# Reordering the LoRA-B split in the ScalarE and VectorE prologues and the last pair's transpose and expert matmuls on TensorE

A Trainium2 kernel in raw Bass, reviewed for correctness before it was run.

## The reference

~~~python
import numpy as np
import jax
import jax.numpy as jnp
def _softmax(x, axis=-1):
    return jax.nn.softmax(x, axis=axis)
def _gelu(x):
    return jax.nn.gelu(x, approximate=True)
def _silu(x):
    return jax.nn.silu(x)
def _sigmoid(x):
    return jax.nn.sigmoid(x)
def _layernorm(x, axis=-1, eps=1e-05):
    m = jnp.mean(x, axis=axis, keepdims=True)
    v = jnp.var(x, axis=axis, keepdims=True)
    return (x - m) / jnp.sqrt(v + eps)
def _scatter_add(tgt, idx, src, axis=0):
    return tgt.at[idx].add(src)
def _segment_sum(src, seg, n):
    return jax.ops.segment_sum(src, seg, n)
kernel_name = 'mk_adaln_ffn_d1_seqx_r4_e3015e'
def setup_inputs(seed: int=0):
    np.random.seed(seed)
    _w = jnp.asarray
    def _rec_inputs():
        import jax
        import jax.numpy as jnp
        _rk = jax.random.key(seed)
        x = -7.109e-05 + 0.9999 * jax.random.normal(jax.random.fold_in(_rk, 1), (64, 64, 1024), jnp.float32)
        _lenS = 64 - jax.random.randint(jax.random.fold_in(_rk, 7), (64,), 0, max(1, 64 // 4) + 1, jnp.int32)
        _lenS2 = 64 - jax.random.randint(jax.random.fold_in(_rk, 8), (64,), 0, max(1, 64 // 4) + 1, jnp.int32)
        itok_B_0_15 = jax.random.randint(jax.random.fold_in(_rk, 11), (64,), 0, 16, jnp.int32)
        return (x, itok_B_0_15)
    x, itok_B_0_15 = _rec_inputs()
    def _L0_cond_setup():
        import jax, jax.numpy as jnp
        import numpy as np
        NUM_CONDITIONS = 16
        IN_CH = 64
        OUT_CH = 64
        B = 64
        T = 1024
        key = jax.random.key(seed)
        k_x, k_w, k_c = jax.random.split(key, 3)
        x = jax.random.normal(k_x, (B, IN_CH, T), dtype=jnp.float32)
        bound = float(np.sqrt(6.0 / IN_CH))
        weights = jax.random.uniform(k_w, (NUM_CONDITIONS, IN_CH, OUT_CH), dtype=jnp.float32, minval=-bound, maxval=bound)
        condition = jax.random.randint(k_c, (B,), 0, NUM_CONDITIONS, dtype=jnp.int64)
        return {'x': x, 'weights': weights, 'condition': condition}
    _L0_cond_all = _L0_cond_setup()
    _L0_cond_in = {k: v for k, v in _L0_cond_all.items() if k in ('weights',)}
    del _L0_cond_all
    def _L0_ffn_setup():
        import jax, jax.numpy as jnp
        import numpy as np
        B, S, D_IN, D_OUT = (2, 512, 1024, 1024)
        E, K, R = (8, 2, 16)
        SCALING = 32.0 / 16.0
        key = jax.random.key(seed)
        ks = jax.random.split(key, 6)
        x = jax.random.normal(ks[0], (B, S, D_IN), dtype=jnp.float32)
        gate_w = jax.random.normal(ks[1], (E, D_IN), dtype=jnp.float32) * 0.02
        base_w = jax.random.normal(ks[2], (D_OUT, D_IN), dtype=jnp.float32) * 0.02
        base_b = jax.random.normal(ks[3], (D_OUT,), dtype=jnp.float32) * 0.02
        lora_A = jax.random.normal(ks[4], (E, R, D_IN), dtype=jnp.float32) * 0.02
        lora_B = jax.random.normal(ks[5], (E, D_OUT, R), dtype=jnp.float32) * 0.02
        return {'x': x, 'gate_w': gate_w, 'base_w': base_w, 'base_b': base_b, 'lora_A': lora_A, 'lora_B': lora_B}
    _L0_ffn_all = _L0_ffn_setup()
    _L0_ffn_in = {k: v for k, v in _L0_ffn_all.items() if k in ('gate_w', 'base_w', 'base_b', 'lora_A', 'lora_B')}
    del _L0_ffn_all
    return {'x': x, 'itok_B_0_15': itok_B_0_15, 'L0_cond_weights': _L0_cond_in['weights'], 'L0_ffn_gate_w': _L0_ffn_in['gate_w'], 'L0_ffn_base_w': _L0_ffn_in['base_w'], 'L0_ffn_base_b': _L0_ffn_in['base_b'], 'L0_ffn_lora_A': _L0_ffn_in['lora_A'], 'L0_ffn_lora_B': _L0_ffn_in['lora_B']}
def reference(x, itok_B_0_15, L0_cond_weights, L0_ffn_gate_w, L0_ffn_base_w, L0_ffn_base_b, L0_ffn_lora_A, L0_ffn_lora_B):
    import jax
    import jax.numpy as jnp
    def _L0_cond_ref(x, weights, condition):
        import jax, jax.numpy as jnp
        import numpy as np
        NUM_CONDITIONS = 16
        IN_CH = 64
        OUT_CH = 64
        B = 64
        T = 1024
        W = weights[condition]
        return jnp.einsum('bct,bcd->bdt', x, W)
    def _L0_ffn_ref(x, gate_w, base_w, base_b, lora_A, lora_B):
        import jax, jax.numpy as jnp
        import numpy as np
        B, S, D_IN, D_OUT = (2, 512, 1024, 1024)
        E, K, R = (8, 2, 16)
        SCALING = 32.0 / 16.0
        gate_logits = jnp.einsum('bsd,ed->bse', x, gate_w)
        weights, selected = jax.lax.top_k(gate_logits, K)
        weights = jax.nn.softmax(weights.astype(jnp.float32), axis=2).astype(x.dtype)
        result = jnp.einsum('bsd,od->bso', x, base_w) + base_b
        w_full = jnp.sum(jax.nn.one_hot(selected, E, dtype=x.dtype) * weights[..., None], axis=2)
        low = jnp.einsum('bsd,erd->ebsr', x, lora_A)
        lora_out = jnp.einsum('ebsr,eor,bse->bso', low, lora_B, w_full)
        result = result + SCALING * lora_out
        return result
    x = x + _L0_ffn_ref(_L0_cond_ref(x, L0_cond_weights, itok_B_0_15), L0_ffn_gate_w, L0_ffn_base_w, L0_ffn_base_b, L0_ffn_lora_A, L0_ffn_lora_B)
    return x
_drawn_inputs = setup_inputs
def setup_inputs(seed=0):
    import zlib
    import numpy as np
    out = dict(_drawn_inputs(seed))
    spreads = {}
    factors = {'L0_ffn_base_b': 4.057}
    for name, (base, spread) in spreads.items():
        noise = np.random.default_rng([zlib.crc32(name.encode()), seed]).standard_normal(out[name].shape)
        drawn = base * np.exp(spread * noise) if base else spread * noise
        out[name] = jnp.asarray(drawn.astype(out[name].dtype))
    for name, factor in factors.items():
        out[name] = (out[name] * factor).astype(out[name].dtype)
    return out
~~~

## The kernel before

This version passed the check below.

~~~python
from contextlib import ExitStack
import concourse.bass as bass
from concourse import mybir
ALU = mybir.AluOpType
ACT = mybir.ActivationFunctionType
F32 = mybir.dt.float32
F32R = mybir.dt.float32r
I32 = mybir.dt.int32
U32 = mybir.dt.uint32
AX_X = mybir.AxisListType.X
P = 128
TOP_K = 2
SCALING = 32.0 / 16.0
def adaln_ffn_kernel(
    nc: bass.Bass,
    x: bass.AP,
    condition: bass.AP,
    cond_w: bass.AP,
    proj_w: bass.AP,
    lora_b: bass.AP,
    base_b: bass.AP,
    out: bass.AP,
):
    B, CH, T = x.shape
    O = out.shape[2]
    ER = lora_b.shape[0]
    N = proj_w.shape[1]
    NE = N - O - ER
    RANK = ER // NE
    KT = T // P
    CONDITIONS = cond_w.shape[1] // CH
    PAIRS = B * CH // P
    HALF_K = KT // 2
    assert 2 * CH == P and ER == P and KT % 2 == 0 and PAIRS % 2 == 0 and O % 8 == 0
    BW = (N + 2) // 3 + (N + 2) // 3 % 2
    BANKS = [(0, BW), (BW, 2 * BW), (2 * BW, N)]
    TAIL = O - 2 * BW
    RANKS = (TAIL, TAIL + ER)
    GATES = (TAIL + ER, TAIL + ER + NE)
    STAGES = 4
    x_pairs = x.rearrange("(n two) c t -> n (two c) t", two=2)
    out_pairs = out.rearrange("(n two) c o -> n (two c) o", two=2)
    with ExitStack() as ctx:
        def sb(name, shape, dt):
            return ctx.enter_context(nc.sbuf_tensor(name, shape, dt))
        def sem(name):
            return ctx.enter_context(nc.semaphore(name))
        w_raw = sb("w_raw", [P, STAGES, N], F32)
        w_hi = sb("w_hi", [P, KT, N], F32R)
        w_lo = sb("w_lo", [P, KT, N], F32R)
        lb_raw = sb("lb_raw", [P, O], F32)
        lb_hi = sb("lb_hi", [P, O], F32R)
        lb_lo = sb("lb_lo", [P, O], F32R)
        bias = sb("bias", [P, O], F32)
        cw = sb("cw", [P, cond_w.shape[1]], F32)
        cond_sb = sb("cond_sb", [1, B], I32)
        ident = sb("ident", [P, P], F32)
        earlier = sb("earlier", [P, NE, NE], F32)
        x_sb = sb("x_sb", [P, 2, T], F32)
        w_pair = sb("w_pair", [P, 2, P], F32)
        y_hi = sb("y_hi", [P, 2, KT, P], F32R)
        y_lo = sb("y_lo", [P, 2, KT, P], F32R)
        res = sb("res", [P, 2, O], F32)
        logits_sb = sb("logits_sb", [P, NE], F32)
        top = sb("top", [P, 1], F32)
        below = sb("below", [P, NE], F32)
        exps = sb("exps", [P, NE], F32)
        greater = sb("greater", [P, NE, NE], F32)
        ties = sb("ties", [P, NE, NE], F32)
        rank = sb("rank", [P, NE], F32)
        chosen = sb("chosen", [P, NE], F32)
        sum_exps = sb("sum_exps", [P, 1], F32)
        scale = sb("scale", [P, 1], F32)
        gate = sb("gate", [P, NE], F32)
        low = sb("low", [P, ER], F32)
        lowT_hi = sb("lowT_hi", [P, P], F32R)
        lowT_lo = sb("lowT_lo", [P, P], F32R)
        acc = ctx.enter_context(nc.psum_tensor("acc", [P, 2, 3, 512], F32))
        mixed = ctx.enter_context(nc.psum_tensor("mixed", [P, 2, 512], F32))
        cond_in = sem("cond_in")
        cw_in = sem("cw_in")
        w_in = [sem(f"w_in{i}") for i in range(STAGES)]
        lb_in = sem("lb_in")
        bias_in = sem("bias_in")
        w_hi_ready = sem("w_hi_ready")
        w_ready = sem("w_ready")
        lb_hi_ready = sem("lb_hi_ready")
        lb_ready = sem("lb_ready")
        w_pair_zero = sem("w_pair_zero")
        ident_zero = sem("ident_zero")
        consts_ready = sem("consts_ready")
        x_in = [sem("x_in0"), sem("x_in1")]
        stored = [sem("stored0"), sem("stored1")]
        sel_ready = sem("sel_ready")
        mix_done = sem("mix_done")
        y_hi_ready = sem("y_hi_ready")
        y_ready = sem("y_ready")
        proj_done = sem("proj_done")
        logits_ready = sem("logits_ready")
        top_ready = sem("top_ready")
        below_ready = sem("below_ready")
        exp_ready = sem("exp_ready")
        compared = sem("compared")
        ties_ready = sem("ties_ready")
        ahead_ready = sem("ahead_ready")
        rank_ready = sem("rank_ready")
        chosen_ready = sem("chosen_ready")
        sum_exps_ready = sem("sum_exps_ready")
        scale_ready = sem("scale_ready")
        gate_ready = sem("gate_ready")
        low_ready = sem("low_ready")
        lowT_done = sem("lowT_done")
        lowT_hi_ready = sem("lowT_hi_ready")
        lowT_ready = sem("lowT_ready")
        lora_done = sem("lora_done")
        sum_ready = sem("sum_ready")
        res_ready = sem("res_ready")
        block = ctx.enter_context(nc.Block())
        LOOPS = (PAIRS - 4) // 2
        @block.sync
        def _(sp):
            sp.dma_start(cond_sb[:, :], condition).then_inc(cond_in, 16)
            for half in range(2):
                sp.dma_start(cw[half * CH:(half + 1) * CH, :], cond_w).then_inc(cw_in, 16)
            def load_x(j, c):
                sp.dma_start(x_sb[:, c % 2, :], x_pairs[2 * j + c]).then_inc(x_in[c % 2], 16)
            load_x(0, 0)
            for k in range(KT):
                if k >= STAGES:
                    sp.wait_ge(w_hi_ready, k - STAGES + 1)
                    sp.wait_ge(w_ready, k - STAGES + 1)
                sp.dma_start(w_raw[:, k % STAGES, :], proj_w[k * P:(k + 1) * P, :]).then_inc(w_in[k % STAGES], 16)
                if k == 2:
                    load_x(0, 1)
            sp.dma_start(bias[:, :], base_b.partition_broadcast(P)).then_inc(bias_in, 16)
            sp.dma_start(lb_raw[:, :], lora_b).then_inc(lb_in, 16)
            def step(j, c, first=False, last=False):
                s = 2 * j + c
                if not last:
                    mixed_halves = 2 * s + 2 if type(j) is int else sp.snap(2 * s + 2)
                    sp.wait_ge(sum_ready, s + 1)
                    sp.wait_ge(mix_done, mixed_halves)
                    load_x(j, c + 2)
                if not first:
                    store(j, c - 1)
            def store(j, c):
                sp.wait_ge(res_ready, 2 * j + c + 1)
                sp.dma_start(out_pairs[2 * j + c], res[:, c % 2, :]).then_inc(stored[c % 2], 16)
            step(0, 0, first=True)
            step(0, 1)
            with sp.Fori(0, LOOPS) as j:
                for u in (2, 3):
                    step(j, u)
            for s in (PAIRS - 2, PAIRS - 1):
                step(0, s, last=True)
            last = PAIRS - 1
            sp.wait_ge(res_ready, PAIRS)
            sp.dma_start(out_pairs[last, :, 0:BW], res[:, last % 2, 0:BW]).then_inc(stored[last % 2], 16)
            sp.dma_start(out_pairs[last, :, 2 * BW:O], res[:, last % 2, 2 * BW:O]).then_inc(stored[last % 2], 16)
            sp.wait_ge(res_ready, PAIRS + 1)
            sp.dma_start(out_pairs[last, :, BW:2 * BW], res[:, last % 2, BW:2 * BW]).then_inc(stored[last % 2], 16)
            sp.wait_ge(stored[0], 16 * (PAIRS // 2))
            sp.wait_ge(stored[1], 16 * (PAIRS // 2 + 2))
        @block.gpsimd
        def _(pool):
            nc.gpsimd.memset(w_pair[:, :, :], 0.0).then_inc(w_pair_zero, 1)
            nc.gpsimd.memset(ident[:, :], 0.0).then_inc(ident_zero, 1)
            nc.gpsimd.memset(earlier[:, :, :], 0.0).then_inc(ident_zero, 1)
            pool.wait_ge(ident_zero, 2)
            for e in range(1, NE):
                nc.gpsimd.memset(earlier[:, e, 0:e], 1.0).then_inc(consts_ready, 1)
            nc.gpsimd.affine_select(out=ident[:, :], in_=ident[:, :], compare_op=ALU.not_equal, fill=1.0, base=0,
                                    pattern=[[-1, P]], channel_multiplier=1).then_inc(consts_ready, 1)
            def select(j, c):
                if c >= 2:
                    pool.wait_ge(mix_done, 2 * (2 * j + c) - 2)
                pool.wait_ge(sum_ready, 2 * j + c - 1) if c >= 2 else pool.wait_ge(consts_ready, NE)
                for b in range(2):
                    if b == 1 or c == 1:
                        pool.wait_ge(sel_ready, 2 * (2 * j + c) + b)
                    half = slice(b * CH, (b + 1) * CH)
                    cond = pool.value_load(cond_sb[0:1, bass.ds(4 * j + 2 * c + b, 1)], min_val=0,
                                           max_val=CONDITIONS - 1)
                    nc.gpsimd.tensor_copy(w_pair[half, c % 2, half], cw[half, bass.ds(cond * CH, CH)]) \
                        .then_inc(sel_ready, 1)
            def add_bias(j, c):
                if c >= 2:
                    pool.wait_ge(stored[c % 2], 16 * (j + c // 2))
                pool.wait_ge(x_in[c % 2], 16 * (j + c // 2 + 1))
                pool.wait_ge(sel_ready, 2 * min(PAIRS, 2 * j + c + 2) if type(j) is int else 2 * (2 * j + c + 2))
                nc.gpsimd.tensor_tensor(res[:, c % 2, :], x_sb[:, c % 2, :], bias[:, :], ALU.add).then_inc(sum_ready, 1)
            pool.wait_ge(cond_in, 16)
            pool.wait_ge(cw_in, 32)
            pool.wait_ge(w_pair_zero, 1)
            select(0, 0)
            select(0, 1)
            pool.wait_ge(bias_in, 16)
            add_bias(0, 0)
            select(0, 2)
            add_bias(0, 1)
            select(0, 3)
            with pool.Fori(0, LOOPS) as j:
                for u in (2, 3):
                    add_bias(j, u)
                    select(j, u + 2)
            add_bias(0, PAIRS - 2)
            add_bias(0, PAIRS - 1)
        @block.scalar
        def _(act):
            def y_high(j, c, h):
                if c >= 2:
                    act.wait_ge(proj_done, 2 * j + c - 1)
                act.wait_ge(mix_done, 2 * (2 * j + c) + h + 1)
                nc.scalar.copy(y_hi[:, c % 2, h * HALF_K:(h + 1) * HALF_K, :],
                               mixed[:, h, :].rearrange("p (k m) -> p k m", m=P)).then_inc(y_hi_ready, 1)
            def gate_exp(j, c):
                act.wait_ge(below_ready, 2 * j + c + 1)
                nc.scalar.activation(exps[:, :], below[:, :], ACT.Exp).then_inc(exp_ready, 1)
            def lowT_high(j, c):
                act.wait_ge(lowT_done, 2 * j + c + 1)
                if c >= 1:
                    act.wait_ge(lora_done, 2 * j + c)
                nc.scalar.copy(lowT_hi[:, :], mixed[:, 0, 0:P]).then_inc(lowT_hi_ready, 1)
            for k in range(KT):
                if k == 0:
                    y_high(0, 0, 0)
                if k == 1:
                    y_high(0, 0, 1)
                act.wait_ge(w_in[k % STAGES], 16 * (k // STAGES + 1))
                nc.scalar.copy(w_hi[:, k, :], w_raw[:, k % STAGES, :]).then_inc(w_hi_ready, 1)
            act.wait_ge(lb_in, 16)
            nc.scalar.copy(lb_hi[:, :], lb_raw[:, :]).then_inc(lb_hi_ready, 1)
            def step(j, c, first=False, last=False):
                if not first:
                    gate_exp(j, c - 1)
                    lowT_high(j, c - 1)
                if not last:
                    y_high(j, c + 1, 0)
                    y_high(j, c + 1, 1)
            step(0, 0, first=True)
            step(0, 1)
            with act.Fori(0, LOOPS) as j:
                for u in (2, 3):
                    step(j, u)
            step(0, PAIRS - 2)
            step(0, PAIRS - 1, last=True)
            gate_exp(0, PAIRS - 1)
            lowT_high(0, PAIRS - 1)
        @block.vector
        def _(dve):
            def y_low(j, c, h):
                dve.wait_ge(y_hi_ready, 2 * (2 * j + c) + h + 1)
                ks = slice(h * HALF_K, (h + 1) * HALF_K)
                nc.vector.tensor_tensor(y_lo[:, c % 2, ks, :], mixed[:, h, :].rearrange("p (k m) -> p k m", m=P),
                                        y_hi[:, c % 2, ks, :].bitcast(F32), ALU.subtract).then_inc(y_ready, 1)
            def gating(j, c):
                n = 2 * j + c + 1
                logits = logits_sb[:, :]
                here = logits.unsqueeze(2).broadcast_to([P, NE, NE])
                other = logits.unsqueeze(1).broadcast_to([P, NE, NE])
                dve.wait_ge(proj_done, n)
                nc.vector.tensor_copy(logits_sb[:, :], acc[:, c % 2, 2, GATES[0]:GATES[1]]).then_inc(logits_ready, 1)
                dve.wait_ge(logits_ready, n)
                nc.vector.reduce_max(top[:, :], logits, AX_X).then_inc(top_ready, 1)
                nc.vector.tensor_tensor(ties[:, :, :], other, here, ALU.is_equal).then_inc(compared, 1)
                dve.wait_ge(top_ready, n)
                nc.vector.tensor_scalar(below[:, :], logits, top[:, :], None, ALU.subtract).then_inc(below_ready, 1)
                nc.vector.tensor_tensor(greater[:, :, :], other, here, ALU.is_gt).then_inc(compared, 1)
                dve.wait_ge(compared, 2 * n)
                nc.vector.tensor_tensor(ties[:, :, :], ties[:, :, :], earlier[:, :, :], ALU.mult) \
                    .then_inc(ties_ready, 1)
                dve.wait_ge(ties_ready, n)
                nc.vector.tensor_tensor(greater[:, :, :], greater[:, :, :], ties[:, :, :], ALU.add) \
                    .then_inc(ahead_ready, 1)
                dve.wait_ge(ahead_ready, n)
                nc.vector.reduce_sum(rank[:, :], greater[:, :, :], AX_X).then_inc(rank_ready, 1)
                dve.wait_ge(rank_ready, n)
                dve.wait_ge(exp_ready, n)
                nc.vector.scalar_tensor_tensor(out=chosen[:, :], in0=rank[:, :], scalar=float(TOP_K), in1=exps[:, :],
                                               op0=ALU.is_lt, op1=ALU.mult).then_inc(chosen_ready, 1)
                dve.wait_ge(chosen_ready, n)
                nc.vector.reduce_sum(sum_exps[:, :], chosen[:, :], AX_X).then_inc(sum_exps_ready, 1)
                dve.wait_ge(sum_exps_ready, n)
                nc.vector.reciprocal(scale[:, :], sum_exps[:, :]).then_inc(scale_ready, 1)
                dve.wait_ge(scale_ready, n)
                nc.vector.tensor_scalar(gate[:, :], chosen[:, :], scale[:, :], SCALING, ALU.mult, ALU.mult) \
                    .then_inc(gate_ready, 1)
                dve.wait_ge(gate_ready, n)
                if c >= 1:
                    dve.wait_ge(lowT_done, n - 1)
                nc.vector.tensor_tensor(low[:, :].rearrange("p (e r) -> p e r", r=RANK),
                                        acc[:, c % 2, 2, RANKS[0]:RANKS[1]].rearrange("p (e r) -> p e r", r=RANK),
                                        gate[:, :].unsqueeze(2).broadcast_to([P, NE, RANK]), ALU.mult) \
                    .then_inc(low_ready, 1)
            def lowT_low(j, c):
                n = 2 * j + c + 1
                dve.wait_ge(lowT_hi_ready, n)
                nc.vector.tensor_tensor(lowT_lo[:, :], mixed[:, 0, 0:P], lowT_hi[:, :].bitcast(F32), ALU.subtract) \
                    .then_inc(lowT_ready, 1)
            def finish(j, c):
                n = 2 * j + c + 1
                dve.wait_ge(lora_done, n)
                dve.wait_ge(sum_ready, n)
                add_bank(c, slice(0, 2))
                add_bank(c, 2).then_inc(res_ready, 1)
            def add_bank(c, b):
                if type(b) is slice:
                    part = res[:, c % 2, 0:2 * BW].rearrange("p (b m) -> p b m", b=2)
                    return nc.vector.tensor_tensor(part, acc[:, c % 2, b, 0:BW], part, ALU.add)
                lo, hi = BANKS[b][0], min(BANKS[b][1], O)
                part = res[:, c % 2, lo:hi]
                return nc.vector.tensor_tensor(part, acc[:, c % 2, b, 0:hi - lo], part, ALU.add)
            for k in range(KT):
                if k == 0:
                    y_low(0, 0, 0)
                if k == 1:
                    y_low(0, 0, 1)
                dve.wait_ge(w_hi_ready, k + 1)
                nc.vector.tensor_tensor(w_lo[:, k, :], w_raw[:, k % STAGES, :], w_hi[:, k, :].bitcast(F32),
                                        ALU.subtract).then_inc(w_ready, 1)
            dve.wait_ge(lb_hi_ready, 1)
            nc.vector.tensor_tensor(lb_lo[:, :], lb_raw[:, :], lb_hi[:, :].bitcast(F32), ALU.subtract) \
                .then_inc(lb_ready, 1)
            dve.wait_ge(consts_ready, NE)
            def step(j, c, first=False, last=False):
                if not first:
                    gating(j, c - 1)
                    lowT_low(j, c - 1)
                if not last:
                    y_low(j, c + 1, 0)
                    y_low(j, c + 1, 1)
                if not first:
                    finish(j, c - 1)
            step(0, 0, first=True)
            step(0, 1)
            with dve.Fori(0, LOOPS) as j:
                for u in (2, 3):
                    step(j, u)
            step(0, PAIRS - 2)
            step(0, PAIRS - 1, last=True)
            gating(0, PAIRS - 1)
            lowT_low(0, PAIRS - 1)
            dve.wait_ge(lora_done, PAIRS)
            dve.wait_ge(sum_ready, PAIRS)
            add_bank(PAIRS - 1, 2)
            add_bank(PAIRS - 1, 0).then_inc(res_ready, 1)
            dve.wait_ge(lora_done, PAIRS + 1)
            add_bank(PAIRS - 1, 1).then_inc(res_ready, 1)
        @block.tensor
        def _(pe):
            PRODUCTS = [(y_hi, w_hi), (y_hi, w_lo), (y_lo, w_hi)]
            def project(c, k, b, product):
                y_part, w_part = PRODUCTS[product]
                lo, hi = BANKS[b]
                return nc.tensor.matmul(acc[:, c % 2, b, 0:hi - lo], y_part[:, c % 2, k, :], w_part[:, k, lo:hi],
                                        start=(k == 0 and product == 0), stop=(k == KT - 1 and product == 2))
            def mix(j, c, h):
                pair = 2 * j + c
                if h == 0:
                    pe.wait_ge(x_in[c % 2], 16 * (j + c // 2 + 1))
                    pe.wait_ge(sel_ready, 2 * pair + 2)
                for k in range(HALF_K):
                    t = (h * HALF_K + k) * P
                    last = nc.tensor.matmul(mixed[:, h, k * P:(k + 1) * P], x_sb[:, c % 2, t:t + P],
                                            w_pair[:, c % 2, :], start=True, stop=True)
                last.then_inc(mix_done, 1)
            def transpose_low(j, c):
                pe.wait_ge(low_ready, 2 * j + c + 1)
                nc.tensor.transpose(mixed[:, 0, 0:P], low[:, :], ident[:, :]).then_inc(lowT_done, 1)
            def experts(c, b):
                lo, hi = BANKS[b][0], min(BANKS[b][1], O)
                for low_part, lb_part in ((lowT_hi, lb_hi), (lowT_hi, lb_lo), (lowT_lo, lb_hi)):
                    last = nc.tensor.matmul(acc[:, c % 2, b, 0:hi - lo], low_part[:, :], lb_part[:, lo:hi],
                                            start=False, stop=(low_part is lowT_lo), skip_group_check=True)
                return last
            def first_step():
                for k in range(KT):
                    if k % HALF_K == 0:
                        pe.wait_ge(y_hi_ready, k // HALF_K + 1)
                    pe.wait_ge(w_hi_ready, k + 1)
                    for b in range(3):
                        project(0, k, b, 0)
                    pe.wait_ge(w_ready, k + 1)
                    for b in range(3):
                        project(0, k, b, 1)
                    if k % HALF_K == 0:
                        pe.wait_ge(y_ready, k // HALF_K + 1)
                    for b in range(3):
                        done = project(0, k, b, 2)
                    if k == 4:
                        mix(0, 1, 0)
                    if k == 5:
                        mix(0, 1, 1)
                done.then_inc(proj_done, 1)
            def step(j, c):
                s = 2 * j + c
                if c >= 2:
                    pe.wait_ge(res_ready, s - 1)
                for k in range(KT):
                    if k % HALF_K == 0:
                        pe.wait_ge(y_ready, 2 * s + k // HALF_K + 1)
                    for product in range(3):
                        for b in range(3):
                            done = project(c, k, b, product)
                    if k == 2:
                        transpose_low(j, c - 1)
                    if k == 3:
                        pe.wait_ge(lowT_ready, s)
                        mix(j, c + 1, 0)
                    if k == 4:
                        mix(j, c + 1, 1)
                    if k == 5:
                        for b in range(3):
                            last = experts(c - 1, b)
                        last.then_inc(lora_done, 1)
                done.then_inc(proj_done, 1)
            def last_step(c):
                pe.wait_ge(res_ready, c - 1)
                pe.wait_ge(y_ready, 2 * c + 2)
                for b in (2, 0, 1):
                    for k in range(KT):
                        for product in range(3):
                            done = project(c, k, b, product)
                        if b == 2 and k == 5:
                            transpose_low(0, c - 1)
                    if b == 2:
                        done.then_inc(proj_done, 1)
                        pe.wait_ge(lowT_ready, c)
                        for before in range(3):
                            last = experts(c - 1, before)
                        last.then_inc(lora_done, 1)
                    if b == 0:
                        transpose_low(0, c)
                        pe.wait_ge(lowT_ready, c + 1)
                        experts(c, 2)
                        experts(c, 0).then_inc(lora_done, 1)
                    if b == 1:
                        experts(c, 1).then_inc(lora_done, 1)
            pe.wait_ge(consts_ready, NE)
            mix(0, 0, 0)
            mix(0, 0, 1)
            first_step()
            pe.wait_ge(lb_ready, 1)
            step(0, 1)
            with pe.Fori(0, LOOPS) as j:
                for u in (2, 3):
                    step(j, u)
            step(0, PAIRS - 2)
            last_step(PAIRS - 1)
def kernel(**inputs):
    import numpy as np
    import concourse.bacc as bacc
    from concourse.bass_utils import run_bass_kernel_spmd
    x = np.ascontiguousarray(inputs["x"])
    lora_a = np.asarray(inputs["L0_ffn_lora_A"])
    E, R, T = lora_a.shape
    base_w = np.asarray(inputs["L0_ffn_base_w"])
    cond_w = np.asarray(inputs["L0_cond_weights"])
    arrays = {
        "x": x,
        "condition": np.ascontiguousarray(inputs["itok_B_0_15"]).reshape(1, -1),
        "cond_w": np.ascontiguousarray(cond_w.transpose(1, 0, 2)).reshape(cond_w.shape[1], -1),
        "proj_w": np.ascontiguousarray(np.concatenate(
            [base_w, lora_a.reshape(E * R, T), np.asarray(inputs["L0_ffn_gate_w"])]).T),
        "lora_b": np.ascontiguousarray(np.asarray(inputs["L0_ffn_lora_B"]).transpose(0, 2, 1)).reshape(E * R, -1),
        "base_b": np.ascontiguousarray(inputs["L0_ffn_base_b"]),
    }
    nc = bacc.Bacc("TRN2", target_bir_lowering=False, num_devices=1)
    args = [nc.dram_tensor(f"in_{name}", a.shape, mybir.dt.from_np(a.dtype), kind="ExternalInput").ap()
            for name, a in arrays.items()]
    shape = (x.shape[0], x.shape[1], base_w.shape[0])
    out = nc.dram_tensor("out", shape, mybir.dt.float32, kind="ExternalOutput").ap()
    adaln_ffn_kernel(nc, *args, out)
    r = run_bass_kernel_spmd(nc, [{f"in_{name}": a for name, a in arrays.items()}], core_ids=[0])
    return r.results[0]["out"]
~~~

## The change

The start-up and tail schedules are tightened without changing any arithmetic. ScalarE and VectorE now split pair 1's mixed activations into high and low parts before they split `lora_b`, which is first needed by the expert matmuls in `step(0, 1)`. In `last_step`, the final transpose and the expert matmuls for banks 2 and 0 move into the bank 1 projection loop. TensorE then has projection work to do while the last pair's gating and low-rank split run on the other engines.

~~~diff
--- before.py
+++ after.py
@@ -227,18 +227,18 @@
                 if k == 1:
                     y_high(0, 0, 1)
                 act.wait_ge(w_in[k % STAGES], 16 * (k // STAGES + 1))
                 nc.scalar.copy(w_hi[:, k, :], w_raw[:, k % STAGES, :]).then_inc(w_hi_ready, 1)
-            act.wait_ge(lb_in, 16)
-            nc.scalar.copy(lb_hi[:, :], lb_raw[:, :]).then_inc(lb_hi_ready, 1)
             def step(j, c, first=False, last=False):
                 if not first:
                     gate_exp(j, c - 1)
                     lowT_high(j, c - 1)
                 if not last:
                     y_high(j, c + 1, 0)
                     y_high(j, c + 1, 1)
             step(0, 0, first=True)
+            act.wait_ge(lb_in, 16)
+            nc.scalar.copy(lb_hi[:, :], lb_raw[:, :]).then_inc(lb_hi_ready, 1)
             step(0, 1)
             with act.Fori(0, LOOPS) as j:
                 for u in (2, 3):
                     step(j, u)
@@ -317,12 +317,8 @@
                     y_low(0, 0, 1)
                 dve.wait_ge(w_hi_ready, k + 1)
                 nc.vector.tensor_tensor(w_lo[:, k, :], w_raw[:, k % STAGES, :], w_hi[:, k, :].bitcast(F32),
                                         ALU.subtract).then_inc(w_ready, 1)
-            dve.wait_ge(lb_hi_ready, 1)
-            nc.vector.tensor_tensor(lb_lo[:, :], lb_raw[:, :], lb_hi[:, :].bitcast(F32), ALU.subtract) \
-                .then_inc(lb_ready, 1)
-            dve.wait_ge(consts_ready, NE)
             def step(j, c, first=False, last=False):
                 if not first:
                     gating(j, c - 1)
                     lowT_low(j, c - 1)
@@ -331,8 +327,12 @@
                     y_low(j, c + 1, 1)
                 if not first:
                     finish(j, c - 1)
             step(0, 0, first=True)
+            dve.wait_ge(lb_hi_ready, 1)
+            nc.vector.tensor_tensor(lb_lo[:, :], lb_raw[:, :], lb_hi[:, :].bitcast(F32), ALU.subtract) \
+                .then_inc(lb_ready, 1)
+            dve.wait_ge(consts_ready, NE)
             step(0, 1)
             with dve.Fori(0, LOOPS) as j:
                 for u in (2, 3):
                     step(j, u)
@@ -422,19 +422,20 @@
                         for product in range(3):
                             done = project(c, k, b, product)
                         if b == 2 and k == 5:
                             transpose_low(0, c - 1)
+                        if b == 1 and k == 0:
+                            transpose_low(0, c)
+                        if b == 1 and k == 4:
+                            pe.wait_ge(lowT_ready, c + 1)
+                            experts(c, 2)
+                            experts(c, 0).then_inc(lora_done, 1)
                     if b == 2:
                         done.then_inc(proj_done, 1)
                         pe.wait_ge(lowT_ready, c)
                         for before in range(3):
                             last = experts(c - 1, before)
                         last.then_inc(lora_done, 1)
-                    if b == 0:
-                        transpose_low(0, c)
-                        pe.wait_ge(lowT_ready, c + 1)
-                        experts(c, 2)
-                        experts(c, 0).then_inc(lora_done, 1)
                     if b == 1:
                         experts(c, 1).then_inc(lora_done, 1)
             pe.wait_ge(consts_ready, NE)
             mix(0, 0, 0)
~~~

## The check

The check is the build for the chip, then a run in the instruction-level simulator with its race detector on. The run must end, and the outputs must be finite and agree with the reference within bounds. The ways it can end:

A. it passes
B. a data race: two accesses to the same memory (SBUF, PSUM or DRAM) that nothing orders, a PSUM bank conflict among them
C. a semaphore race: a wait that different increments can meet, or an increment or clear that is not ordered with a wait and can change what the wait sees
D. deadlock or hang: instructions wait on each other for ever, whether the build finds the cycle, the simulator stops, or the run times out
E. NaN or inf turns up in an output or on the way
F. wrong values: finite, but they differ from the reference by more than the check allows
G. a read of memory that was never written or still holds another tile's data, or an access out of bounds
H. the build refuses the kernel: no space, an operand or instruction that the hardware rules do not allow, or a check of the builder such as low-precision accumulation
I. the chip stops the program with an error

## The review, before the run

Sizes: PAIRS = 32, KT = 8, NE = 8 and BW = 388. `acc` is `[P, 2, 3, 512]` fp32, so each `[c % 2, b]` slice is one whole 2 KiB bank. `mixed` takes the remaining two banks.

**Prologue, deadlock.** ScalarE now runs `y_high(0, 1, h)`, which waits `mix_done` >= 3 and 4, before it copies `lb_hi`.
- Those increments come from `mix(0, 1, 0)` and `mix(0, 1, 1)` at k = 4 and 5 of `first_step`.
- To get there TensorE needs at most `w_hi_ready` 6, `w_ready` 6, `y_ready` 2, `x_in[1]` 16 and `sel_ready` 4. None of these depends on `lora_b`.
- `pe.wait_ge(lb_ready, 1)` comes after `first_step()`, so both mixes are already issued.
- VectorE's `y_low(0, 1, h)` needs `y_hi_ready` 3 and 4, then `lb_hi_ready`. The chain is mix, `y_high`, `lb_hi`, `lb_lo`, `lb_ready`, `step(0, 1)`, with no cycle.
- SP queues the `lb_raw` load after the weight loads, and those wait only on `w_hi_ready` and `w_ready` up to 4.

**Prologue, ordering of data.** `lb_raw` has one writer and is never reused. VectorE reads it behind `lb_hi_ready`, which follows ScalarE's `act.wait_ge(lb_in, 16)`. TensorE reads `lb_hi` and `lb_lo` behind `lb_ready`, so both are covered. `dve.wait_ge(consts_ready, NE)` moves later but still precedes the first `gating`, the only VectorE reader of `earlier`. `y_low` uses no constants. TensorE waits for `consts_ready` itself before reading `ident`. The moved operations share no buffer with `y_high` or `y_low`, so no same-engine hazard appears.

**Tail, `mixed` bank 0.** `transpose_low(0, 31)` now follows the k = 0 products of bank 1. Earlier readers of that bank are `y_high`/`y_low` for pair 31, closed by `y_ready` 64, and `lowT_high`/`lowT_low` for pair 30, closed by `pe.wait_ge(lowT_ready, c)` with c = 31. `last_step` contains no mix.

**Tail, `low` and `lowT`.** `low_ready` 32 needs `gating(0, 31)`, which needs `proj_done` 32 (end of the b = 2 loop), `exp_ready` 32 and `lowT_done` 31 (transpose at b = 2, k = 5). `lowT_high(0, 31)` waits `lowT_done` 32 and `lora_done` 31, so the pair 30 experts have finished with `lowT_hi`. `lowT_low` follows through `lowT_hi_ready`. TensorE waits `lowT_ready` 32 at b = 1, k = 4, after the transpose that feeds it, so the handshake is acyclic.

**Semaphore counts.** `lora_done` gets 30 increments from steps 1 to 30, 31 after the pair 30 experts, 32 after `experts(c, 0)` and 33 after `experts(c, 1)`. VectorE's waits for PAIRS and PAIRS + 1 still mean banks 2 and 0, then bank 1. The `done` carrying `proj_done` is still the last b = 2 projection.

**PSUM conflicts.** This is the place deserving least trust. After `lora_done` 32, VectorE reads `acc[:, 1, 2]` and `acc[:, 1, 0]` while TensorE finishes k = 5..7 and the bank 1 experts in `acc[:, 1, 1]`. These are different banks, and the old version had the same overlap. Gating reads `acc[:, 1, 2]` while TensorE writes `acc[:, 1, 0]` and `acc[:, 1, 1]`. `experts(31, 2)` writes bank 2 only after `lowT_ready` 32, which follows VectorE's last gating read. The `acc[:, 1, 1]` restart is covered by `res_ready` 30 from `finish` of pair 29.

**Accumulation groups.** The bank 1 group is open while the transpose and the bank 2 and 0 experts issue. The Trainium skill's PSUM page confines a starting matmul's clearing of written bits to its own bank, so bank 1's partial sum survives. Banks 2 and 0 have all 24 products before their `start=False` experts. The unchanged `step` already interleaves a transpose and experts with open groups.

**Output and numerics.** SP's final stores still use `res_ready` 32 and 33 on disjoint columns. Each bank receives the same products in the same order, so values do not change. No shape, dtype or allocation changes.

Chances: A 95%, B 2%, C 0.5%, D 1%, E 0.2%, F 0.6%, G 0.3%, H 0.3%, I 0.1%.

Forecast: A

## The result

The version passed the check.

## Which parts matter

Each of these was run through the same check:

- the change without its part at lines 231 to 232 (from `act.wait_ge(lb_in, 16)`) of the kernel before: failed with a data race ("RaceCondition: Single-core race (core 0) / WRITE(lb_hi) without proper synchronization with prior op WRITE(lb_hi) which is Activation instruction #11, but this WRITE is only synchronized with Activation instructions through #8. / Prior Instruction I-494 : ACT TensorCopy wait:S[lb_in]>=16 out=[dt.float32r@lb_hi_set:[[1024, 128], [1, 1024]]] in=[dt.float32@lb_raw_set:[[1024, 128], [1, 1024]]]  update:S[lb_hi_ready]++1")
- the change without its part at lines 321 to 324 (from `dve.wait_ge(lb_hi_ready, 1)`) of the kernel before: failed with a data race ("RaceCondition: Single-core race (core 0) / WRITE(lb_lo) without proper synchronization with prior op WRITE(lb_lo) which is DVE instruction #11, but this WRITE is only synchronized with DVE instructions through #8. / Prior Instruction I-604 : DVE TensorTensor wait:S[lb_hi_ready]>=1 out=[dt.float32r@lb_lo_set:[[1024, 128], [1, 1024]]] in=[dt.float32@lb_raw_set:[[1024, 128], [1, 1024]], dt.float32@lb_hi_set:[[1024, 128], [1, 1024]]] op=AluOpType.subtract  update:S[lb_ready]++1")
- the change without its part at lines 335 to 335 (from `step(0, 1)`) of the kernel before: deadlocked ("DeadlockException: Deadlock detected! / simulate(): machine quiescent with 9 timeline(s) still parked — deadlock: /   core 0 I-1529: parked on SemWait { wait: SyncWait { sync_type: semaphore, id: 117, ant_name: Some("stored0"), wait_mode: sem_ge_reg, wait_value: None, wait_reg: Some("Pool_tmp_327") }, receive_overhead_ns: 8 }")

## Why

**Prologue, who waits for whom.** In code order, TensorE runs `first_step()` with `mix(0, 1, 0)` and `mix(0, 1, 1)`, then `pe.wait_ge(lb_ready, 1)`, then `step(0, 1)`. ScalarE's moved copy follows `y_high(0, 1, h)`, which waits for `mix_done` 3 and 4. VectorE's moved subtraction follows `y_low(0, 1, h)`. So the mixes come first, `lb_hi` and `lb_lo` next, and the `lb_ready` wait last. Nothing in `first_step()` needs `lora_b`.

The left-out runs fit this chain. ScalarE's prologue issues `y_high(0, 0, 0)`, the k = 0 copy, `y_high(0, 0, 1)`, then the k = 1 to 7 copies. That is ten instructions, so an `lb_hi` copy in the old place is #11 and the k = 5 copy is #8. With the old copy kept, the second write of `lb_hi` is reported as "only synchronized with Activation instructions through #8". That is what the chain predicts: `mix(0, 1, 1)` is issued after k = 5, which waited for `w_hi_ready` 6. VectorE gives the same numbers for `lb_lo`, with two `y_low` and eight `w_lo` instructions ahead of it. The chain through the mixes therefore reaches the k = 5 weight split and no further.

**The move must be a move.** Those two runs keep both the old and the new instruction. Each then has two writes of one buffer on one engine, and queue order did not satisfy the race detector. The passing version writes `lb_hi` and `lb_lo` once each, and TensorE reads them behind `lb_ready`.

In the third run VectorE's insertion before `step(0, 1)` is missing, so `lb_ready` has no increment at all. In code order TensorE's `pe.wait_ge(lb_ready, 1)` precedes `step(0, 1)`, whose `experts` give the first `lora_done`. `finish(0, 0)` needs that, and the first store needs `finish`. GpSimd runs `add_bias(0, 1)` and `select(0, 3)`, then enters its loop at j = 0, u = 2, where it waits for `stored[0]` >= 16. The message shows a `stored0` wait on a register named `Pool_tmp_327`, which agrees. GpSimd is downstream of the stall; the missing increment is the cause.

A slip that was not run: hoisting `pe.wait_ge(lb_ready, 1)` above `first_step()`. TensorE would wait for VectorE's `lb_lo`, which now sits behind `y_low(0, 1, h)`, and that waits for mixes later in TensorE's own queue.

**Tail.** `transpose_low(0, c)` overwrites `mixed[:, 0, 0:P]`. Pair 31's mixed values have been consumed (`pe.wait_ge(y_ready, 2 * c + 2)`), and so has pair 30's transpose (`pe.wait_ge(lowT_ready, c)`). At b = 1 the transpose at k = 0 precedes the `lowT_ready` wait for 32 at k = 4. Putting that wait ahead of the transpose would make TensorE wait for its own later instruction (not run).

`lora_done` still reaches 32 after `experts(c, 0)` and 33 after `experts(c, 1)`, so VectorE's two final waits keep their meaning. The bank 1 group stays open while the transpose and the other experts write other banks. The Trainium skill's PSUM page limits a starting matmul's clearing of written bits to its own bank.

**Not settled.** No run leaves out a part of the TensorE tail or ScalarE's insertion alone. The tail's safety rests on reading plus the pass of the whole.

## On a chip

The pass does not show that the tail overlap saves time on a chip; nothing shown settles that. The code lets VectorE read `acc[:, 1, 2]` and `acc[:, 1, 0]` while TensorE may still be writing `acc[:, 1, 1]`; the Trainium skill's PSUM page reports accesses to different banks running clean, but this kernel has no chip run shown.

## The review in hindsight

The forecast of A was right. The deciding step was tracing the new prologue chain and finding that "None of these depends on `lora_b`", with the `lb_ready` wait placed after both mixes.

Its bound of `w_hi_ready` 6 and `w_ready` 6 is borne out by the left-out runs, where each detector message stops at instruction #8, the k = 5 split on that engine. The tail argument, with the `lowT_ready` 32 wait placed after the transpose that feeds it and the `lora_done` values 31, 32 and 33 counted, agrees with the pass, though no separate run tests it.

The review did not spell out that `lb_hi` and `lb_lo` must each still be written exactly once after the move. The left-out runs show that condition matters, but the printed diff meets it.

## What to carry to other kernels

When a semaphore-signalled instruction is moved within an engine's queue, check that the old copy is gone and the new one is present: a duplicate write on one engine raced here, and a missing increment deadlocked. Then list what the instruction now sits behind and confirm that none of it depends on the signal the instruction gives. In a deadlock report, trace the parked wait back to an increment that never comes, since the engine named may be far downstream.
